# A change to a kernel

A Trainium2 kernel in raw Bass. Each change is traced through the code before it is run; then its result is given, and at the end why.

## The inputs

The reference program's inputs, by name, type and shape:

~~~text
x: float32 [32, 256, 512]
adj: float32 [32, 256, 256]
L0_gnn_router_w: float32 [512, 4]
L0_gnn_router_b: float32 [4]
L0_gnn_expert_w: float32 [4, 512, 512]
L0_gnn_bn_gamma: float32 [4, 512]
L0_gnn_bn_beta: float32 [4, 512]
L1_gnn_Wq: float32 [512, 512]
L1_gnn_Wk: float32 [512, 512]
L1_gnn_Wv: float32 [512, 512]
L1_gnn_Wo: float32 [512, 512]
~~~

## The kernel

This version passes the check below. Parts that the changes do not touch are left out, as marked.

~~~python
from contextlib import ExitStack
import concourse.bass as bass
from concourse import mybir
F32 = mybir.dt.float32
F32R = mybir.dt.float32r
BF16 = mybir.dt.bfloat16
F16 = mybir.dt.float16
U32 = mybir.dt.uint32
ALU = mybir.AluOpType
ACT = mybir.ActivationFunctionType
AX_X = mybir.AxisListType.X
P = 128
B = 32
N = 256
D = 512
E = 4
H = 16
HD = D // H
NT = N // P
KT = D // P
HPT = P // HD
PAIRS = B // 2
SCALE = float(D) ** -0.5
LN_EPS = 1e-5
BN_EPS = 1e-5
BIG = 3.0e38
HALF = KT // 2
VW = 3 * HD + 2
LEAD = 4
FIRST = 4
HILO = ((0, 0), (0, 1), (1, 0))
def build(nc, x, adj, adj_t, router_w, router_b, expert_w, gamma, beta, attn_w, out):
    with ExitStack() as ctx:
        def sem(name):
            return ctx.enter_context(nc.semaphore(name))
        scratch = nc.dram_tensor("out_t_scratch", (B, P, KT * N), F32, kind="Internal").ap()
        x_rows = x.rearrange("b (t p) d -> b p t d", p=P)
        out_rows = out.rearrange("b (t p) d -> b p t d", p=P)
        adj_rows = adj.rearrange("b (t p) m -> b p t m", p=P)
        adj_t_rows = adj_t.rearrange("b (t p) n -> b p t n", p=P)
        expert_rows = expert_w.rearrange("e (k p) d -> e p k d", p=P)
        attn_rows = attn_w.rearrange("w (k p) d -> (w k) p d", p=P)
        def sb(name, shape, dt=F32, stack=ctx):
            return stack.enter_context(nc.sbuf_tensor(name, shape, dt))
        attn_hi = sb("attn_hi", [P, 4 * KT, D], F32R)
        with nc.sbuf_tensor("raw_w", [P, E * KT, D], F32) as raw_w:
            pass
        attn_lo = sb("attn_lo", [P, 4 * KT, D], F32R)
        ident = sb("ident", [P, P])
        ident16 = sb("ident16", [P, P], F16)
        neg_half = sb("neg_half", [P, 2])
        out_moments = sb("out_moments", [P, B, KT, 6])
        top1_row = sb("top1_row", [1, B])
        bn_apply = sb("bn_apply", [P, 2, B, KT])
        def ps(name, shape, dt=F32, stack=ctx):
            return stack.enter_context(nc.psum_tensor(name, shape, dt))
        ident_zero = sem("ident_zero")
        ident_ready = sem("ident_ready")
        small_landed = sem("small_landed")
        raw_w_landed = [sem(f"raw_w_landed{e}") for e in range(E)]
        expert_hi_ready = sem("expert_hi_ready")
        expert_lo_ready = sem("expert_lo_ready")
        pads_ready = sem("pads_ready")
        x_landed = [sem(f"x_landed{u}") for u in range(2)]
        adj_t_landed = [sem(f"adj_t_landed{u}") for u in range(2)]
        attn_raw_landed = sem("attn_raw_landed")
        attn_hi_ready = sem("attn_hi_ready")
        attn_lo_ready = sem("attn_lo_ready")
        partials_ready = sem("partials_ready")
        moments_ready = sem("moments_ready")
        pool_step = sem("pool_step")
        ln_ready = sem("ln_ready")
        h_ready = sem("h_ready")
        ht_in_psum = sem("ht_in_psum")
        ht_hi_ready = sem("ht_hi_ready")
        ht_lo_ready = sem("ht_lo_ready")
        logits_in_psum = sem("logits_in_psum")
        logits_ready = sem("logits_ready")
        best_ready = sem("best_ready")
        index_ready = sem("index_ready")
        support_in_psum = sem("support_in_psum")
        support_hi_ready = sem("support_hi_ready")
        support_lo_ready = sem("support_lo_ready")
        adj_hi_ready = sem("adj_hi_ready")
        adj_ready = sem("adj_ready")
        out_in_psum = sem("out_in_psum")
        out_t_ready = sem("out_t_ready")
        out_moments_ready = sem("out_moments_ready")
        out_t_stored = [sem(f"out_t_stored{u}") for u in range(2)]
        top1_ready = sem("top1_ready")
        top1_spread = sem("top1_spread")
        bn_step = sem("bn_step")
        bn_var_ready = sem("bn_var_ready")
        bn_inv_step = sem("bn_inv_step")
        bn_ready = sem("bn_ready")
        def wait_past(eng, which, value):
            if not isinstance(value, int) or value > 0:
                eng.wait_ge(which, value)
        waits_passed = sem("waits_passed")
        def wait_alone(eng, which, value):
            eng.wait_ge(which, value)
            eng.sem_inc(waits_passed, 1)
        with ExitStack() as one:
# ... lines 104 to 121 left out
            best = sb("best", [1, 8], F32, one)
            index = sb("index", [1, 2, 8], U32, one)
            support_hl = sb("support_hl", [P, 2, NT, D], F32R, one)
            out_t = sb("out_t", [P, 2, KT, N], F32, one)
            ones_row = sb("ones_row", [1, P], F32, one)
            x_flat = x_in[:].rearrange("p u t d -> p (u t d)")
            taken = [0]
            def tmp(*shape):
                size = 1
                for s in shape:
                    size *= s
                taken[0] += size
                names = " ".join("abcd"[:len(shape)])
                return x_flat[:, taken[0] - size:taken[0]].rearrange(f"p ({names}) -> p {names}", **dict(zip("abcd", shape)))
# ... lines 136 to 148 left out
            ps_ht = ps("ps_ht", [P, KT, N], F32, one)
            ps_support = ps("ps_support", [P, NT, D], F32, one)
            ps_out = ps("ps_out", [P, KT, N], F32, one)
            ps_small = ps("ps_small", [P, 512], F32, one)
            block = one.enter_context(nc.Block())
            @block.sync
            def _(sp):
                def load_x(i, u):
                    sp.dma_start(x_in[:, u], x_rows[2 * i + u]).then_inc(x_landed[u], 16)
                def load_adj(i, u):
                    sp.dma_start(adj_t_in[:, u], adj_t_rows[2 * i + u]).then_inc(adj_t_landed[u], 16)
# ... lines 160 to 173 left out
                def pair(i, last):
                    wait_past(sp, attn_lo_ready, i)
                    sp.dma_start(attn_raw[:], attn_rows[i]).then_inc(attn_raw_landed, 16)
                    for u in range(2):
                        b = 2 * i + u
                        if not last:
                            sp.wait_ge(adj_ready, b + 1)
                            load_adj(i + 1, u)
                        if not last and u == 0:
                            sp.wait_ge(h_ready, b + 2)
                            load_x(i + 1, 1)
                        if u == 1 and (not isinstance(i, int) or i < PAIRS - 2):
                            sp.wait_ge(h_ready, b + 2)
                            load_x(i + 2, 0)
                        sp.wait_ge(out_t_ready, b + 1)
                        sp.dma_start(scratch[b], out_t[:, u].rearrange("p k n -> p (k n)")).then_inc(out_t_stored[u], 16)
# ... lines 190 to 197 left out
            def _(pool):
# ... lines 199 to 207 left out
                def normaliser(i, u):
                    b = 2 * i + u
                    wait_past(pool, ln_ready, b)
                    wait_alone(pool, moments_ready, b + 1)
                    pool.tensor_scalar(ln_tmp[:, 0], moments[:, u, :, 1], LN_EPS, 1.0, ALU.add, ALU.mult)
                    pool.tensor_scalar(ln_tmp[:, 1], moments[:, u, :, 0], -1.0, 1.0, ALU.mult, ALU.mult).then_inc(pool_step, 1)
                    pool.wait_ge(pool_step, 2 * b + 1)
                    pool.tensor_tensor(ln_scale[:, u], ln_tmp[:, 0], neg_half[:], ALU.pow).then_inc(pool_step, 1)
                    pool.wait_ge(pool_step, 2 * b + 2)
                    pool.tensor_tensor(ln_shift[:, u], ln_tmp[:, 1], ln_scale[:, u], ALU.mult).then_inc(ln_ready, 1)
                def split_adj(i, u):
                    b = 2 * i + u
                    wait_alone(pool, adj_t_landed[u], 16 * (i + 1))
                    pool.tensor_copy(adj_t_hl[:, u, 0], adj_t_in[:, u]).then_inc(adj_hi_ready, 1)
                    pool.wait_ge(adj_hi_ready, b + 1)
                    pool.tensor_tensor(adj_t_hl[:, u, 1], adj_t_in[:, u], adj_t_hl[:, u, 0].bitcast(F32),
                                       ALU.subtract).then_inc(adj_ready, 1)
                def split_attn(i):
                    wait_alone(pool, attn_raw_landed, 16 * (i + 1))
                    pool.tensor_copy(attn_hi[:, i], attn_raw[:]).then_inc(attn_hi_ready, 1)
                    pool.wait_ge(attn_hi_ready, i + 1)
                    pool.tensor_tensor(attn_lo[:, i], attn_raw[:], attn_hi[:, i].bitcast(F32),
                                       ALU.subtract).then_inc(attn_lo_ready, 1)
                normaliser(0, 0)
                normaliser(0, 1)
                split_adj(0, 0)
                split_adj(0, 1)
                def pair(i, last):
                    for u in range(2):
                        b = 2 * i + u
                        if not last:
                            normaliser(i + 1, u)
                        if u == 0:
                            split_attn(i)
                        if not last:
                            wait_alone(pool, out_in_psum, b + 1)
                            split_adj(i + 1, u)
                pair(0, False)
                with pool.Fori(1, PAIRS - 1) as i:
                    pair(i, False)
                pair(PAIRS - 1, True)
                pool.wait_ge(bn_var_ready, 1)
                pool.tensor_tensor(einv, evar, bn_half[:], ALU.pow).then_inc(bn_inv_step, 1)
            @block.scalar
            def _(act):
                def split_expert(e):
                    act.wait_ge(raw_w_landed[e], 16)
                    for k in range(KT * e, KT * (e + 1)):
                        act.activation(expert_hi[:, k], raw_w[:, k], ACT.Copy).then_inc(expert_hi_ready, 1)
                def normalise(i, u):
                    act.wait_ge(ln_ready, 2 * i + u + 1)
                    for t in range(NT):
                        op = act.activation(h[:, u, t], x_in[:, u, t], ACT.Relu, bias=ln_shift[:, u, t:t + 1],
                                            scale=ln_scale[:, u, t:t + 1])
                    op.then_inc(h_ready, 1)
                def ht_high(i, u):
                    act.wait_ge(ht_in_psum, 2 * i + u + 1)
                    for k in range(KT):
                        act.activation(ht_hl[:, u, 0, k], ps_ht[:, k], ACT.Copy,
                                       accum_out=h_sum[:, u, k:k + 1]).then_inc(ht_hi_ready, 1)
                normalise(0, 0)
                split_expert(0)
                ht_high(0, 0)
                normalise(0, 1)
                for e in range(1, E):
                    split_expert(e)
                def pair(i, last):
                    for u in range(2):
                        b = 2 * i + u
                        ni, nu = (i, 1) if u == 0 else (i + 1, 0)
                        more = u == 0 or not last
                        wait_past(act, out_in_psum, b)
                        for t in range(NT):
                            act.wait_ge(support_in_psum, NT * b + t + 1)
                            act.activation(support_hl[:, 0, t], ps_support[:, t], ACT.Copy).then_inc(support_hi_ready, 1)
                        if more:
                            ht_high(ni, nu)
                        if not last:
                            normalise(i + 1, u)
                        act.wait_ge(out_in_psum, b + 1)
                        wait_past(act, out_t_stored[u], 16 * i)
                        act.activation(out_t[:, u], ps_out[:], ACT.Copy).then_inc(out_t_ready, 1)
                pair(0, False)
                with act.Fori(1, PAIRS - 1) as i:
                    pair(i, False)
                pair(PAIRS - 1, True)
            @block.vector
            def _(dve):
                def row_moments(i, u):
                    wait_past(dve, moments_ready, 2 * i + u)
                    dve.wait_ge(x_landed[u], 16 * (i + 1))
                    for t in range(NT):
                        op = dve.bn_stats(partials[:, t], x_in[:, u, t])
                    op.then_inc(partials_ready, 1)
                    wait_alone(dve, partials_ready, 2 * i + u + 1)
                    for t in range(NT):
                        op = dve.bn_aggr(moments[:, u, t], partials[:, t])
                    op.then_inc(moments_ready, 1)
                def ht_low(i, u):
                    for k in range(0, KT, HALF):
                        dve.wait_ge(ht_hi_ready, KT * (2 * i + u) + k + HALF)
                        dve.tensor_tensor(ht_hl[:, u, 1, k:k + HALF], ps_ht[:, k:k + HALF],
                                          ht_hl[:, u, 0, k:k + HALF].bitcast(F32), ALU.subtract).then_inc(ht_lo_ready, 1)
                def choose(i, u):
                    b = 2 * i + u
                    wait_past(dve, index_ready, b)
                    dve.wait_ge(logits_in_psum, b + 1)
                    dve.scalar_tensor_tensor(out=logits[0:1, 0:E], in0=ps_small[0:1, 0:E], scalar=1.0 / N,
                                             in1=router_bias[:], op0=ALU.mult, op1=ALU.add).then_inc(logits_ready, 1)
                    wait_alone(dve, logits_ready, b + 1)
                    dve.max(best[:], logits[:]).then_inc(best_ready, 1)
                    wait_alone(dve, best_ready, b + 1)
                    dve.max_index(index[:, u], best[:], logits[:]).then_inc(index_ready, 1)
                    dve.wait_ge(index_ready, b + 1)
                    dve.tensor_copy(top1_row[0:1, bass.ds(b, 1)], index[:, u, 0:1]).then_inc(top1_ready, 1)
                step = [0]
                def then(op):
                    step[0] += 1
                    op.then_inc(bn_step, 1)
                    dve.wait_ge(bn_step, step[0])
                def count_graphs():
                    dve.wait_ge(top1_spread, 1)
                    then(dve.tensor_copy(top1_all, ps_small[:, 0:B]))
                    for e in range(E):
                        op = dve.tensor_scalar(onehot[:, e], top1_all, float(e), None, ALU.is_equal)
                    then(op)
                    then(dve.tensor_reduce(ecount, onehot, AX_X, ALU.add))
                    then(dve.tensor_scalar(ecount, ecount, float(N), 1.0, ALU.mult, ALU.max))
                    then(dve.reciprocal(ecount, ecount))
                dve.memset(logits[:], -BIG)
                dve.memset(ones_row[:], 1.0).then_inc(pads_ready, 1)
                dve.wait_ge(pads_ready, 1)
                dve.wait_ge(small_landed, 64)
                row_moments(0, 0)
                row_moments(0, 1)
                ht_low(0, 0)
                for k in range(KT * E):
                    dve.wait_ge(expert_hi_ready, k + 1)
                    dve.tensor_tensor(expert_lo[:, k], raw_w[:, k], expert_hi[:, k].bitcast(F32),
                                      ALU.subtract).then_inc(expert_lo_ready, 1)
                choose(0, 0)
                def pair(i, last):
                    for u in range(2):
                        b = 2 * i + u
                        ni, nu = (i, 1) if u == 0 else (i + 1, 0)
                        more = u == 0 or not last
                        for t in range(NT):
                            dve.wait_ge(support_hi_ready, NT * b + t + 1)
                            dve.tensor_tensor(support_hl[:, 1, t], ps_support[:, t], support_hl[:, 0, t].bitcast(F32),
                                              ALU.subtract).then_inc(support_lo_ready, 1)
                            if t == 0 and not last:
                                row_moments(i + 1, u)
                        if more:
                            ht_low(ni, nu)
                            choose(ni, nu)
                        else:
                            count_graphs()
                        dve.wait_ge(out_t_ready, b + 1)
                        for k in range(KT):
                            op = dve.bn_stats(out_moments[:, b, k], out_t[:, u, k])
                        op.then_inc(out_moments_ready, 1)
                pair(0, False)
                with dve.Fori(1, PAIRS - 1) as i:
                    pair(i, False)
                pair(PAIRS - 1, True)
                dve.wait_ge(out_moments_ready, B)
                m = out_moments[:].rearrange("p b k s -> p s k b")
                half = float(N // 2)
                dve.tensor_tensor(gtmp[:, 0], m[:, 1], m[:, 1], ALU.mult)
                dve.tensor_tensor(gtmp[:, 1], m[:, 4], m[:, 4], ALU.mult)
                then(dve.tensor_tensor(gsum[:, 0], m[:, 1], m[:, 4], ALU.add))
                then(dve.tensor_tensor(gtmp[:, 0], gtmp[:, 0], gtmp[:, 1], ALU.add))
                then(dve.tensor_tensor(gsum[:, 1], m[:, 2], m[:, 5], ALU.add))
                dve.tensor_scalar(gsum[:, 0], gsum[:, 0], half, None, ALU.mult)
                then(dve.scalar_tensor_tensor(out=gsum[:, 1], in0=gtmp[:, 0], scalar=half, in1=gsum[:, 1],
                                              op0=ALU.mult, op1=ALU.add))
                mask = onehot.unsqueeze(2).to_broadcast([P, E, KT, B])
                for s in range(2):
                    then(dve.tensor_tensor(pick, gsum[:, s].unsqueeze(1).to_broadcast([P, E, KT, B]), mask, ALU.mult))
                    then(dve.tensor_reduce(esum[:, s], pick, AX_X, ALU.add))
                for s in range(2):
                    then(dve.tensor_tensor(emean[:, s], esum[:, s], ecount.unsqueeze(2).to_broadcast([P, E, KT]), ALU.mult))
                then(dve.tensor_tensor(etmp, emean[:, 0], emean[:, 0], ALU.mult))
                then(dve.tensor_tensor(evar, emean[:, 1], etmp, ALU.subtract))
                dve.tensor_scalar(evar, evar, BN_EPS, None, ALU.add).then_inc(bn_var_ready, 1)
                dve.wait_ge(bn_inv_step, 1)
                then(dve.tensor_tensor(eab[:, 0], einv, bn_gb[:, 0], ALU.mult))
                then(dve.tensor_tensor(etmp, emean[:, 0], eab[:, 0], ALU.mult))
                then(dve.tensor_tensor(eab[:, 1], bn_gb[:, 1], etmp, ALU.subtract))
                for s in range(2):
                    pv = pick.rearrange("p e k b -> p (e k b)").rearrange("p (b k e) -> p b k e", b=B, k=KT)
                    then(dve.tensor_tensor(pv, onehot.rearrange("p e b -> p b e").unsqueeze(2).to_broadcast([P, B, KT, E]),
                                           eab[:, s].rearrange("p e k -> p k e").unsqueeze(1).to_broadcast([P, B, KT, E]), ALU.mult))
                    then(dve.tensor_reduce(bn_apply[:, s], pv, AX_X, ALU.add))
            @block.tensor
            def _(pe):
                chosen = pe.alloc_register("chosen_expert")
                def transpose_h(i, u):
                    b = 2 * i + u
                    pe.wait_ge(h_ready, b + 1)
                    wait_past(pe, ht_lo_ready, KT // HALF * b)
                    for k in range(KT):
                        for t in range(NT):
                            op = pe.transpose(ps_ht[:, k, t * P:(t + 1) * P], h[:, u, t, k * P:(k + 1) * P], ident[:])
                    op.then_inc(ht_in_psum, 1)
                def route(i, u):
                    b = 2 * i + u
                    pe.wait_ge(ht_hi_ready, KT * (b + 1))
                    wait_past(pe, index_ready, b)
                    for k in range(KT):
                        op = pe.matmul(ps_small[0:1, 0:E], h_sum[:, u, k:k + 1], router[:, k], start=(k == 0), stop=(k == KT - 1))
                    op.then_inc(logits_in_psum, 1)
                def support(i, u, t, w):
                    b = 2 * i + u
                    wait_past(pe, support_lo_ready, NT * b)
                    for n, (s, m) in enumerate(HILO):
                        if (s, m) == (1, 0):
                            pe.wait_ge(ht_lo_ready, KT // HALF * (b + 1))
                        for k in range(KT):
                            weights = (expert_hi, expert_lo)[m]
                            op = pe.matmul(ps_support[:, t], ht_hl[:, u, s, k, t * P:(t + 1) * P],
                                           weights[:, bass.ds(w + k, 1), :].rearrange("p o d -> p (o d)"),
                                           start=(n == 0 and k == 0), stop=(n == 2 and k == KT - 1))
                    op.then_inc(support_in_psum, 1)
                def aggregate(i, u, tiles):
                    b = 2 * i + u
                    if tiles[0] == 0:
                        pe.wait_ge(adj_ready, b + 1)
                        wait_past(pe, out_t_ready, b)
                    for t in range(NT):
                        if tiles[0] == 0:
                            pe.wait_ge(support_lo_ready, NT * b + t + 1)
                        for k in tiles:
                            for n, (s, m) in enumerate(HILO):
                                op = pe.matmul(ps_out[:, k], support_hl[:, s, t, k * P:(k + 1) * P], adj_t_hl[:, u, m, t],
                                               start=(n == 0 and t == 0), stop=(n == 2 and t == NT - 1))
                    if tiles[0] == 1:
                        op.then_inc(out_in_psum, 1)
                pe.wait_ge(ident_ready, 1)
                transpose_h(0, 0)
                pe.wait_ge(small_landed, 64)
                route(0, 0)
                pe.wait_ge(expert_lo_ready, KT * E)
                def pair(i, last):
                    for u in range(2):
                        b = 2 * i + u
                        ni, nu = (i, 1) if u == 0 else (i + 1, 0)
                        more = u == 0 or not last
                        wait_alone(pe, index_ready, b + 1)
                        pe.reg_load(chosen, index[0:1, u, 0:1])
                        w = pe.snap(chosen, min_val=0, max_val=E - 1) * KT
                        support(i, u, 0, w)
                        support(i, u, 1, w)
                        if more:
                            transpose_h(ni, nu)
                        if not more:
                            pe.wait_ge(top1_ready, B)
                            pe.matmul(ps_small[:, 0:B], ones_row[:], top1_row[:], start=True, stop=True).then_inc(top1_spread, 1)
                        aggregate(i, u, (0, HALF))
                        if more:
                            route(ni, nu)
                        aggregate(i, u, (1, HALF + 1))
                pair(0, False)
                with pe.Fori(1, PAIRS - 1) as i:
                    pair(i, False)
                pair(PAIRS - 1, True)
        phase_two(nc, ctx, wait_alone, wait_past, x_rows, adj_rows, scratch, out_rows, attn_hi, attn_lo, ident, ident16, neg_half, bn_apply)
EARLY, MID, LATE = 0.0, 0.25, 0.5
AT_Y = 4 + MID
AT_QK3 = (5 + MID, 6 + MID)
AT_NORM = (5 + LATE, 5 + LATE)
AT_H = (7 + MID, 7 + LATE)
AT_QK = {0: (8 + LATE, 9 + LATE), 1: (13 + LATE, 14 + MID), 2: (15 + MID, 16 + MID)}
AT_V = {0: (10 + MID, 11 + MID), 1: (12 + MID, 12 + MID)}
AT_O = (13 + EARLY, 17 + EARLY)
OUT = {"qk3": (6 + EARLY, 6 + MID), "h0": (7 + EARLY, 7 + MID), "h1": (7 + MID, 7 + LATE),
       "qk0": (9 + EARLY, 9 + MID), "v0": (11 + EARLY, 11 + MID), "v1": (12 + EARLY, 12 + MID), "o0": (13 + EARLY, 13 + EARLY),
       "qk1": (14 + EARLY, 14 + MID), "qk2": (16 + EARLY, 16 + MID), "o1": (17 + EARLY, 17 + EARLY)}
GATHER_LATER = (5,)
AT_PROJECT = {0: (17 + LATE, 18 + MID), 1: (18 + MID, 19 + MID)}
AT_BIAS = 17
AT_APPLY = 18
QK_BANK = (1, 1, 0, 0)
H_BANK = (1, 0)
def phase_two(nc, ctx, wait_alone, wait_past, x_rows, adj_rows, scratch, out_rows, attn_hi, attn_lo, ident, ident16,
              neg_half, bn_apply):
    def sem(name):
        return ctx.enter_context(nc.semaphore(name))
    def sb(name, shape, dt=F32):
        return ctx.enter_context(nc.sbuf_tensor(name, shape, dt))
    def ps(name, shape, dt=F32):
        return ctx.enter_context(nc.psum_tensor(name, shape, dt))
    x_in = sb("x2_in", [P, 2, NT, D])
    y = sb("y", [P, 2, KT, N])
    adj_in = sb("adj_in", [P, NT, N])
    bias = sb("bias", [P, 2, NT, N])
    scale_shift = sb("scale_shift", [P, 2, KT])
    x1 = sb("x1", [P, 2, NT, D])
    partials = sb("partials2", [P, NT, 6])
    moments = sb("moments2", [P, NT, 2])
    ln_tmp = sb("ln_tmp2", [P, 2, NT])
    ln_scale = sb("ln_scale2", [P, NT])
    ln_shift = sb("ln_shift2", [P, NT])
    h2 = sb("h2", [P, NT, D])
    h2t = sb("h2t", [P, 2, KT, N], F32R)
    q = sb("q", [P, 2, 2, KT, N], F32R)
    k_ = sb("k", [P, 2, 2, KT, N], F32R)
    v = sb("v", [P, 2, NT, H, VW], BF16)
    v_rest = sb("v_rest", [P, NT, D])
    a = sb("a", [P, 2, NT, N])
    least = sb("least", [P, 4, NT])
    nonzero = sb("nonzero", [P, 2, NT, H])
    prob = sb("prob", [P, 4, NT, N])
    prob16 = sb("prob16", [P, 4, 2, NT, N], F16)
    pt = sb("pt", [P, 2, 2, NT, N], F16)
    o_raw = sb("o_raw", [P, NT, 2, HD])
    row_sum = sb("row_sum", [P, NT, 2])
    row_scale = sb("row_scale", [P, NT, 2])
    o = sb("o", [P, NT, H, HD])
    ot = sb("ot", [P, 2, KT, N], F32R)
    result = sb("result", [P, 2, NT, D])
    ps_g = ps("ps_g", [P, 2, 512])
    ps_s = ps("ps_s", [P, 2, NT, N])
# ... lines 531 to 574 left out
    def head_at(i, u, h, last):
        if h < 0 or (h >= H and last):
            return None
        if h < H:
            return i, u, h
        return (i, 1, h - H) if u == 0 else (i + 1, 0, h - H)
    def nxt(i, u):
        return (i, 1) if u == 0 else (i + 1, 0)
    def run(eng, slot):
        def pair(i, last):
            for u in range(2):
                for s in range(FIRST, FIRST + H):
                    slot(i, u, s, last and u == 1, last)
        for s in range(-LEAD, FIRST):
            slot(0, 0, s, False, False)
        pair(0, False)
        with eng.Fori(1, PAIRS - 1) as i:
            pair(i, False)
        pair(PAIRS - 1, True)
    block = ctx.enter_context(nc.Block())
    @block.sync
    def _(sp):
        def load(i, u):
            b = 2 * i + u
            sp.dma_start(y[:, u].rearrange("p k n -> p (k n)"), scratch[b]).then_inc(landed[u], 16)
            sp.dma_start(x_in[:, u], x_rows[b]).then_inc(landed[u], 16)
        def load_adj(i, u):
            sp.dma_start(adj_in[:], adj_rows[2 * i + u]).then_inc(adj_landed, 16)
# ... lines 603 to 607 left out
        def pair(i, last):
            for u in range(2):
                b = 2 * i + u
                if not last:
                    sp.wait_ge(x1_ready, NT * (b + 1))
                    load(i + 1, u)
                    sp.wait_ge(bias_ready, b + 2)
                    load_adj(i + 1, u)
                for t in range(NT):
                    sp.wait_ge(result_ready, NT * b + t + 1)
                    sp.dma_start(out_rows[b][:, t], result[:, u, t]).then_inc(stored[u], 16)
# ... lines 619 to 625 left out
    def _(pool):
        def double_adj(i, u):
            b = 2 * i + u
            pool.wait_ge(adj_landed, 16 * (b + 1))
            pool.tensor_tensor(bias[:, u], adj_in[:], adj_in[:], ALU.add).then_inc(bias_ready, 1)
        def apply_bn(i, u):
            b = 2 * i + u
            wait_past(pool, y_ready, b)
            pool.tensor_copy(scale_shift[:], bn_apply[:, :, bass.ds(b, 1)].rearrange("p s o k -> p s (o k)")
                             ).then_inc(scale_shift_ready, 1)
            wait_alone(pool, scale_shift_ready, b + 1)
            wait_alone(pool, landed[u], 32 * (i + 1))
            for k in range(KT):
                op = pool.tensor_scalar(y[:, u, k], y[:, u, k], scale_shift[:, 0, k:k + 1], scale_shift[:, 1, k:k + 1],
                                        ALU.mult, ALU.add)
            op.then_inc(y_ready, 1)
        def normaliser(i, u):
            b = 2 * i + u
            for t in range(NT):
                wait_past(pool, h2_ready[t], b)
            wait_alone(pool, moments_ready, b + 1)
            pool.tensor_scalar(ln_tmp[:, 0], moments[:, :, 1], LN_EPS, 1.0, ALU.add, ALU.mult)
            pool.tensor_scalar(ln_tmp[:, 1], moments[:, :, 0], -1.0, 1.0, ALU.mult, ALU.mult).then_inc(pool_step, 1)
            pool.wait_ge(pool_step, 2 * b + 1)
            pool.tensor_tensor(ln_scale[:], ln_tmp[:, 0], neg_half[:], ALU.pow).then_inc(pool_step, 1)
            pool.wait_ge(pool_step, 2 * b + 2)
            pool.tensor_tensor(ln_shift[:], ln_tmp[:, 1], ln_scale[:], ALU.mult).then_inc(ln_ready, 1)
        def split_v(i, u, t):
            n = NT * (2 * i + u) + t + 1
            rest = v_rest[:, t].rearrange("p (h d) -> p h d", h=H)
            wait_alone(pool, v_rest_ready, n)
            pool.tensor_copy(v[:, u, t, :, HD:2 * HD], rest).then_inc(v2_ready, 1)
            pool.wait_ge(v2_ready, n)
            pool.tensor_tensor(v[:, u, t, :, 2 * HD:3 * HD], rest, v[:, u, t, :, HD:2 * HD],
                               ALU.subtract).then_inc(v3_ready, 1)
        def split_prob(i, u, h):
            g = H * (2 * i + u) + h
            wait_past(pool, pt_in_psum, g - 3)
            wait_alone(pool, exp_ready, g + 1)
            pool.tensor_scalar(prob16[:, h % 4, 0], prob[:, h % 4], 1.0, 1.0, ALU.mult, ALU.mult).then_inc(p_hi_ready, 1)
            pool.wait_ge(p_hi_ready, g + 1)
            pool.tensor_tensor(prob16[:, h % 4, 1], prob[:, h % 4], prob16[:, h % 4, 0], ALU.subtract).then_inc(p_lo_ready, 1)
        double_adj(0, 0)
        apply_bn(0, 0)
# ... lines 670 to 678 left out
        def slot(i, u, s, last, last_pair):
            ni, nu = nxt(i, u)
            if s == AT_Y - MID + 1 and not last:
                normaliser(ni, nu)
            if not last:
                for t in range(NT):
                    if s == AT_V[t][1] - MID + 1:
                        split_v(ni, nu, t)
            if s == AT_BIAS and not last_pair:
                pool.wait_ge(biased_ready, H * (2 * i + u + 1))
                double_adj(i + 1, u)
            if s == AT_APPLY and not last_pair:
                apply_bn(i + 1, u)
            if head := head_at(i, u, s + LEAD, last):
# ... lines 693 to 695 left out
    def _(act):
        def normalise(i, u):
            b = 2 * i + u
            wait_past(act, h2t_in_psum, 2 * b)
            act.wait_ge(ln_ready, b + 1)
            act.activation(h2[:, 0], x1[:, u, 0], ACT.Relu, bias=ln_shift[:, 0:1], scale=ln_scale[:, 0:1]
                           ).then_inc(h2_ready[0], 1)
        def h2t_high(i, u, half):
            act.wait_ge(h2t_in_psum, 2 * (2 * i + u) + half + 1)
            act.activation(h2t[:, 0, 2 * half:2 * half + 2], ps_g[:, H_BANK[half]], ACT.Relu).then_inc(h2t_hi_ready, 1)
        def qk_high(i, u, t):
            act.wait_ge(qk_in_psum, KT * (2 * i + u) + t + 1)
            act.activation(q[:, u, 0, t], ps_g[:, QK_BANK[t], 0:N], ACT.Copy, scale=SCALE)
            act.activation(k_[:, u, 0, t], ps_g[:, QK_BANK[t], N:2 * N], ACT.Copy).then_inc(qk_hi_ready, 1)
        def v_high(i, u, t):
            act.wait_ge(v_in_psum, NT * (2 * i + u) + t + 1)
            act.activation(v[:, u, t, :, 0:HD], ps_g[:, t].rearrange("p (h d) -> p h d", h=H), ACT.Copy).then_inc(v1_ready, 1)
        def ot_high(i, u, half):
            b = 2 * i + u
            wait_past(act, projected, NT * b)
            act.wait_ge(ot_in_psum, 2 * b + half + 1)
            act.activation(ot[:, 0, 2 * half:2 * half + 2], ps_g[:, half], ACT.Copy).then_inc(ot_hi_ready, 1)
        def softmax_exp(i, u, h):
            g = H * (2 * i + u) + h
            wait_past(act, p_lo_ready, g - 3)
            act.wait_ge(biased_ready, g + 1)
            for t in range(NT):
                op = act.activation(prob[:, h % 4, t], a[:, h % 2, t], ACT.Exp, bias=least[:, h % 4, t:t + 1], scale=-1.0)
            op.then_inc(exp_ready, 1)
        def pt_out(i, u, h):
            g = H * (2 * i + u) + h
            wait_past(act, pv_in_psum, g - 1)
            act.wait_ge(pt_in_psum, g + 1)
            act.activation(pt[:, h % 2], ps_pt[:, h % 2], ACT.Copy).then_inc(pt_ready, 1)
        normalise(0, 0)
        for half in range(2):
# ... lines 732 to 737 left out
        def pieces(i, u, at, last):
            ni, nu = nxt(i, u)
            if at == AT_NORM[0] and not last:
                normalise(ni, nu)
            for half in range(2):
                if at == OUT[f"o{half}"][0]:
# ... lines 744 to 748 left out
            for half in range(2):
                if at == OUT[f"h{half}"][0]:
                    h2t_high(ni, nu, half)
            for t in AT_QK:
                if at == OUT[f"qk{t}"][0]:
                    qk_high(ni, nu, t)
            for t in AT_V:
                if at == OUT[f"v{t}"][0]:
                    v_high(ni, nu, t)
        def slot(i, u, s, last, last_pair):
            pieces(i, u, s + EARLY, last)
            if head := head_at(i, u, s + LEAD, last):
                softmax_exp(*head)
            pieces(i, u, s + MID, last)
            if head := head_at(i, u, s + 2, last):
                pt_out(*head)
            pieces(i, u, s + LATE, last)
        run(act, slot)
    @block.vector
    def _(dve):
        def residual_one(i, u):
            b = 2 * i + u
            dve.wait_ge(landed[u], 32 * (i + 1))
            for t in range(NT):
                dve.wait_ge(y_in_psum, NT * b + t + 1)
                dve.scalar_tensor_tensor(out=x1[:, u, t], in0=ps_g[:, t], scalar=0.0, in1=x_in[:, u, t],
                                         op0=ALU.max, op1=ALU.add).then_inc(x1_ready, 1)
        def row_moments(i, u):
            b = 2 * i + u
            wait_past(dve, moments_ready, b)
            wait_past(dve, ln_ready, b)
            dve.wait_ge(x1_ready, NT * (b + 1))
            for t in range(NT):
                op = dve.bn_stats(partials[:, t], x1[:, u, t])
            op.then_inc(partials_ready, 1)
            wait_alone(dve, partials_ready, b + 1)
            for t in range(NT):
                op = dve.bn_aggr(moments[:, t], partials[:, t])
            op.then_inc(moments_ready, 1)
        def normalise(i, u):
            b = 2 * i + u
            wait_past(dve, h2t_in_psum, 2 * b)
            dve.wait_ge(ln_ready, b + 1)
            dve.tensor_scalar(h2[:, 1], x1[:, u, 1], ln_scale[:, 1:2], ln_shift[:, 1:2], ALU.mult, ALU.add
                              ).then_inc(h2_ready[1], 1)
        def h2t_low(i, u, half):
            dve.wait_ge(h2t_hi_ready, 2 * (2 * i + u) + half + 1)
            dve.scalar_tensor_tensor(out=h2t[:, 1, 2 * half:2 * half + 2].rearrange("p k n -> p (k n)"),
                                     in0=ps_g[:, H_BANK[half]], scalar=0.0,
                                     in1=h2t[:, 0, 2 * half:2 * half + 2].rearrange("p k n -> p (k n)").bitcast(F32),
                                     op0=ALU.max, op1=ALU.subtract).then_inc(h2t_lo_ready, 1)
        def qk_low(i, u, t):
            dve.wait_ge(qk_hi_ready, KT * (2 * i + u) + t + 1)
            dve.scalar_tensor_tensor(out=q[:, u, 1, t], in0=ps_g[:, QK_BANK[t], 0:N], scalar=SCALE,
                                     in1=q[:, u, 0, t].bitcast(F32), op0=ALU.mult, op1=ALU.subtract)
            dve.tensor_tensor(k_[:, u, 1, t], ps_g[:, QK_BANK[t], N:2 * N], k_[:, u, 0, t].bitcast(F32),
                              ALU.subtract).then_inc(qk_lo_ready, 1)
        def v_remainder(i, u, t):
            dve.wait_ge(v1_ready, NT * (2 * i + u) + t + 1)
            dve.tensor_tensor(v_rest[:, t].rearrange("p (h d) -> p h d", h=H), ps_g[:, t].rearrange("p (h d) -> p h d", h=H),
                              v[:, u, t, :, 0:HD], ALU.subtract).then_inc(v_rest_ready, 1)
        def add_bias(i, u, h):
            g = H * (2 * i + u) + h
# ... lines 812 to 839 left out
        def ot_low(i, u, half):
            dve.wait_ge(ot_hi_ready, 2 * (2 * i + u) + half + 1)
            dve.tensor_tensor(ot[:, 1, 2 * half:2 * half + 2].rearrange("p k n -> p (k n)"), ps_g[:, half],
                              ot[:, 0, 2 * half:2 * half + 2].rearrange("p k n -> p (k n)").bitcast(F32),
                              ALU.subtract).then_inc(ot_lo_ready, 1)
        def residual_two(i, u, t):
            wait_past(dve, stored[u], 16 * NT * i)
            dve.wait_ge(projected, NT * (2 * i + u) + t + 1)
            dve.tensor_tensor(result[:, u, t], ps_g[:, t], x1[:, u, t], ALU.add).then_inc(result_ready, 1)
# ... lines 849 to 858 left out
        def pieces(i, u, at, last):
            ni, nu = nxt(i, u)
            if at == AT_NORM[1] and not last:
                normalise(ni, nu)
            for half in range(2):
                if at == OUT[f"o{half}"][1]:
# ... lines 865 to 872 left out
            for half in range(2):
                if at == OUT[f"h{half}"][1]:
                    h2t_low(ni, nu, half)
            for t in AT_QK:
                if at == OUT[f"qk{t}"][1]:
                    qk_low(ni, nu, t)
            for t in AT_V:
                if at == OUT[f"v{t}"][1]:
                    v_remainder(ni, nu, t)
        def slot(i, u, s, last, last_pair):
            pieces(i, u, s + EARLY, last)
            if s == AT_Y - MID and not last:
                residual_one(*nxt(i, u))
            if head := head_at(i, u, s + LEAD, last):
                add_bias(*head)
            if s == AT_Y - MID and not last:
                row_moments(*nxt(i, u))
            pieces(i, u, s + MID, last)
            pieces(i, u, s + LATE, last)
            for behind in range(2):
                if (head := head_at(i, u, s - behind, last)) and head[2] % 2 == 1 and behind == (head[2] in GATHER_LATER):
                    gather_two(head[0], head[1], head[2] // 2)
        run(dve, slot)
    @block.tensor
    def _(pe):
        def y_back(i, u):
            b = 2 * i + u
            pe.wait_ge(y_ready, b + 1)
            for t in range(NT):
                wait_past(pe, result_ready, NT * (b - 2) + t + 1)
                for k in range(KT):
                    op = pe.transpose(ps_g[:, t, k * P:(k + 1) * P], y[:, u, k, t * P:(t + 1) * P], ident[:])
                op.then_inc(y_in_psum, 1)
        def transpose_h2(i, u, half):
            b = 2 * i + u
            if half == 0:
                for t in range(NT):
                    pe.wait_ge(h2_ready[t], b + 1)
            else:
                wait_past(pe, qk_lo_ready, KT * b)
            for k in range(2 * half, 2 * half + 2):
                for t in range(NT):
                    c = k % 2 * N + t * P
                    op = pe.transpose(ps_g[:, H_BANK[half], c:c + P], h2[:, t, k * P:(k + 1) * P], ident[:])
            op.then_inc(h2t_in_psum, 1)
        def project_qk(i, u, t, w):
            b = 2 * i + u
            if w == 0 and t == 1:
                pe.wait_ge(v_rest_ready, NT * (b + 1))
            if w == 0 and t == 2:
                wait_past(pe, ot_lo_ready, 2 * b - 1)
            for half in range(2):
                if t == 0 and w == 0:
                    pe.wait_ge(h2t_lo_ready, 2 * b + half + 1)
                for s, m in HILO:
                    for k in range(2 * half, 2 * half + 2):
                        op = pe.matmul(ps_g[:, QK_BANK[t], w * N:(w + 1) * N],
                                       (attn_hi, attn_lo)[s][:, w * KT + k, t * P:(t + 1) * P], h2t[:, m, k],
                                       start=((s, m) == HILO[0] and k == 0), stop=((s, m) == HILO[2] and k == KT - 1))
            if w == 1:
                op.then_inc(qk_in_psum, 1)
        def last_qk(i, u, w, last):
            if w == 0 and last:
                pe.wait_ge(result_ready, NT * (2 * i + u))
            elif w == 0:
                pe.wait_ge(x1_ready, NT * (2 * i + u + 1) + 1)
            project_qk(i, u, KT - 1, w)
        def project_v(i, u, t, half):
            if half == 0 and t == 1:
                pe.wait_ge(qk_lo_ready, KT * (2 * i + u) + 1)
            for s, m in HILO:
                for k in range(2 * half, 2 * half + 2):
                    op = pe.matmul(ps_g[:, t], h2t[:, s, k, t * P:(t + 1) * P], (attn_hi, attn_lo)[m][:, 2 * KT + k],
                                   start=((s, m) == HILO[0] and k == 0), stop=((s, m) == HILO[2] and k == KT - 1))
            if half == 1:
                op.then_inc(v_in_psum, 1)
        def score(i, u, h):
            g = H * (2 * i + u) + h
            wait_past(pe, biased_ready, g - 1)
            pe.wait_ge(qk_lo_ready, KT * (2 * i + u) + h // HPT + 1)
            rows = slice(h % HPT * HD, h % HPT * HD + HD)
            for t in range(NT):
                for n, (s, m) in enumerate(HILO):
                    op = pe.matmul(ps_s[:, h % 2, t], q[rows, u, s, h // HPT, t * P:(t + 1) * P], k_[rows, u, m, h // HPT],
                                   start=(n == 0), stop=(n == 2))
            op.then_inc(scores_in_psum, 1)
        def transpose_prob(i, u, h):
            g = H * (2 * i + u) + h
            wait_past(pe, pt_ready, g - 1)
            pe.wait_ge(p_lo_ready, g + 1)
            for part in range(2):
                for m in range(NT):
                    for t in range(NT):
                        op = pe.transpose(ps_pt[:, h % 2, part, m, t * P:(t + 1) * P],
                                          prob16[:, h % 4, part, t, m * P:(m + 1) * P], ident16[:])
            op.then_inc(pt_in_psum, 1)
        def times_v(i, u, h):
# ... lines 970 to 976 left out
            for t in range(NT):
                c = (2 * t + h % 2) * VW
                for n, (part, m) in enumerate([(part, m) for part in range(2) for m in range(NT)]):
                    op = pe.matmul(ps_o[:, h // 2 % 2, c:c + VW], pt[:, h % 2, part, m, t * P:(t + 1) * P], v[:, u, m, h],
                                   start=(n == 0), stop=(n == 3))
            op.then_inc(pv_in_psum, 1)
        def transpose_o(i, u, half, last):
            b = 2 * i + u
            pe.wait_ge(o_ready, H // 2 * b + 4 * half + 4)
            if last and half == 0:
                pe.wait_ge(qk_lo_ready, KT * (b + 1))
            elif half == 0:
                pe.wait_ge(v_rest_ready, NT * (b + 1) + 1)
            elif not last:
                pe.wait_ge(qk_lo_ready, KT * (b + 1) + 2)
            flat = o[:].rearrange("p t h d -> p t (h d)")
# ... lines 993 to 997 left out
        def project_o(i, u, t, half, last):
            b = 2 * i + u
            if t == 0:
                pe.wait_ge(ot_lo_ready, 2 * b + half + 1)
            if t == 0 and half == 0 and not last:
                pe.wait_ge(qk_lo_ready, KT * (b + 1) + 3)
            for s, m in HILO:
                for k in range(2 * half, 2 * half + 2):
                    op = pe.matmul(ps_g[:, t], ot[:, s, k, t * P:(t + 1) * P], (attn_hi, attn_lo)[m][:, 3 * KT + k],
                                   start=((s, m) == HILO[0] and k == 0), stop=((s, m) == HILO[2] and k == KT - 1))
            if half == 1:
                op.then_inc(projected, 1)
# ... lines 1010 to 1021 left out
        def pieces(i, u, at, last):
            ni, nu = nxt(i, u)
            if at in AT_O:
                transpose_o(i, u, AT_O.index(at), last)
            if at in AT_QK3:
                last_qk(i, u, AT_QK3.index(at), last)
            for t in AT_PROJECT:
                for half in range(2):
# ... lines 1030 to 1033 left out
            if at == AT_Y:
                y_back(ni, nu)
            if at in AT_H:
                transpose_h2(ni, nu, AT_H.index(at))
            for t in AT_QK:
                if at in AT_QK[t]:
                    project_qk(ni, nu, t, AT_QK[t].index(at))
            for t in AT_V:
                for half in range(2):
                    if at == AT_V[t][half]:
                        project_v(ni, nu, t, half)
        def slot(i, u, s, last, last_pair):
            pieces(i, u, s + EARLY, last)
            if head := head_at(i, u, s + LEAD, last):
                score(*head)
            pieces(i, u, s + MID, last)
            if head := head_at(i, u, s, last):
                times_v(*head)
            if head := head_at(i, u, s + 2, last):
                transpose_prob(*head)
            pieces(i, u, s + LATE, last)
        run(pe, slot)
def kernel(**inputs):
# ... lines 1057 to 1059 left out
    def tiled(a):
        return a.reshape(E, KT, P).transpose(2, 0, 1)
# ... lines 1062 to 1074 left out
    args = [nc.dram_tensor(name, a.shape, mybir.dt.from_np(a.dtype), kind="ExternalInput").ap() for name, a in arrays.items()]
    out = nc.dram_tensor("out", (B, N, D), F32, kind="ExternalOutput").ap()
# ... lines 1077 to 1079 left out
~~~

## The check

Each version is built for the chip and then run in the instruction-level simulator with its race detector on. The run must end, and the outputs must be finite and agree with the reference within bounds. A version can fail by a data race, a semaphore race, a deadlock, NaN or inf, wrong values, a read of memory that it has not written, or a refusal by the build. The simulator fills memory that was never written with NaN and refuses most reads of bytes that still belong to an earlier tile. The race detector takes semaphore waits and drains, with what follows from them, as order. Queue order serves between TensorE's matmuls and transposes, except in the row-tile case below; on another engine it does not order a compute instruction's write after an earlier compute instruction's read, whatever the distance. It also counts as data races, when nothing orders them, two engines on one PSUM bank and 32-partition quadrant, reads included; two matmuls from different row tiles of one tiling mode into one bank and quadrant; and two Pool instructions in which different Q7 cores both read or both write the same 16 partitions, the cores being counted from each operand's start partition. A wait on an engine's compute instruction covers its earlier compute instructions. Most reads of SBUF or PSUM bytes last written under another tensor's name are refused, padding included.

## Change 1, to the kernel above

~~~diff
--- before.py
+++ after.py
@@ -28,6 +28,8 @@
 VW = 3 * HD + 2
 LEAD = 4
 FIRST = 4
+SUPPORT_PIECES = ((0, slice(0, D)), (1, slice(0, D // 2)), (1, slice(D // 2, D)))
+SP = len(SUPPORT_PIECES)
 HILO = ((0, 0), (0, 1), (1, 0))
 def build(nc, x, adj, adj_t, router_w, router_b, expert_w, gamma, beta, attn_w, out):
     with ExitStack() as ctx:
@@ -277,11 +279,12 @@
                         ni, nu = (i, 1) if u == 0 else (i + 1, 0)
                         more = u == 0 or not last
                         wait_past(act, out_in_psum, b)
-                        for t in range(NT):
+                        for n, (t, cols) in enumerate(SUPPORT_PIECES):
                             act.wait_ge(support_in_psum, NT * b + t + 1)
-                            act.activation(support_hl[:, 0, t], ps_support[:, t], ACT.Copy).then_inc(support_hi_ready, 1)
-                        if more:
-                            ht_high(ni, nu)
+                            act.activation(support_hl[:, 0, t, cols], ps_support[:, t, cols], ACT.Copy
+                                           ).then_inc(support_hi_ready, 1)
+                            if n == 0 and more:
+                                ht_high(ni, nu)
                         if not last:
                             normalise(i + 1, u)
                         act.wait_ge(out_in_psum, b + 1)
@@ -351,14 +354,15 @@
                         b = 2 * i + u
                         ni, nu = (i, 1) if u == 0 else (i + 1, 0)
                         more = u == 0 or not last
-                        for t in range(NT):
-                            dve.wait_ge(support_hi_ready, NT * b + t + 1)
-                            dve.tensor_tensor(support_hl[:, 1, t], ps_support[:, t], support_hl[:, 0, t].bitcast(F32),
-                                              ALU.subtract).then_inc(support_lo_ready, 1)
-                            if t == 0 and not last:
+                        for n, (t, cols) in enumerate(SUPPORT_PIECES):
+                            dve.wait_ge(support_hi_ready, SP * b + n + 1)
+                            dve.tensor_tensor(support_hl[:, 1, t, cols], ps_support[:, t, cols],
+                                              support_hl[:, 0, t, cols].bitcast(F32), ALU.subtract).then_inc(support_lo_ready, 1)
+                            if n == 0 and not last:
                                 row_moments(i + 1, u)
+                            if n == 0 and more:
+                                ht_low(ni, nu)
                         if more:
-                            ht_low(ni, nu)
                             choose(ni, nu)
                         else:
                             count_graphs()
@@ -410,6 +414,9 @@
                         for t in range(NT):
                             op = pe.transpose(ps_ht[:, k, t * P:(t + 1) * P], h[:, u, t, k * P:(k + 1) * P], ident[:])
                     op.then_inc(ht_in_psum, 1)
+                def take_index(i, u):
+                    wait_alone(pe, index_ready, 2 * i + u + 1)
+                    pe.reg_load(chosen, index[0:1, u, 0:1])
                 def route(i, u):
                     b = 2 * i + u
                     pe.wait_ge(ht_hi_ready, KT * (b + 1))
@@ -419,7 +426,7 @@
                     op.then_inc(logits_in_psum, 1)
                 def support(i, u, t, w):
                     b = 2 * i + u
-                    wait_past(pe, support_lo_ready, NT * b)
+                    wait_past(pe, support_lo_ready, SP * b)
                     for n, (s, m) in enumerate(HILO):
                         if (s, m) == (1, 0):
                             pe.wait_ge(ht_lo_ready, KT // HALF * (b + 1))
@@ -435,9 +442,9 @@
                         pe.wait_ge(adj_ready, b + 1)
                         wait_past(pe, out_t_ready, b)
                     for t in range(NT):
-                        if tiles[0] == 0:
-                            pe.wait_ge(support_lo_ready, NT * b + t + 1)
                         for k in tiles:
+                            if tiles[0] == 0:
+                                pe.wait_ge(support_lo_ready, SP * b + (1 if t == 0 else 2 + k // HALF))
                             for n, (s, m) in enumerate(HILO):
                                 op = pe.matmul(ps_out[:, k], support_hl[:, s, t, k * P:(k + 1) * P], adj_t_hl[:, u, m, t],
                                                start=(n == 0 and t == 0), stop=(n == 2 and t == NT - 1))
@@ -448,24 +455,25 @@
                 pe.wait_ge(small_landed, 64)
                 route(0, 0)
                 pe.wait_ge(expert_lo_ready, KT * E)
+                take_index(0, 0)
                 def pair(i, last):
                     for u in range(2):
                         b = 2 * i + u
                         ni, nu = (i, 1) if u == 0 else (i + 1, 0)
                         more = u == 0 or not last
-                        wait_alone(pe, index_ready, b + 1)
-                        pe.reg_load(chosen, index[0:1, u, 0:1])
                         w = pe.snap(chosen, min_val=0, max_val=E - 1) * KT
                         support(i, u, 0, w)
+                        if more:
+                            transpose_h(ni, nu)
                         support(i, u, 1, w)
                         if more:
-                            transpose_h(ni, nu)
-                        if not more:
+                            route(ni, nu)
+                        else:
                             pe.wait_ge(top1_ready, B)
                             pe.matmul(ps_small[:, 0:B], ones_row[:], top1_row[:], start=True, stop=True).then_inc(top1_spread, 1)
                         aggregate(i, u, (0, HALF))
                         if more:
-                            route(ni, nu)
+                            take_index(ni, nu)
                         aggregate(i, u, (1, HALF + 1))
                 pair(0, False)
                 with pe.Fori(1, PAIRS - 1) as i:
~~~

### Trace

1. The hunks, in order.
- Constants: `SUPPORT_PIECES` has three entries, (0, 0:512), (1, 0:256) and (1, 256:512), and `SP` = 3.
- ACT pair: the copy `ps_support` -> `support_hl[:, 0]` goes by piece. `support_hi_ready` now rises 3 per graph, and `ht_high` moves to after piece 0.
- DVE pair: the low part goes by piece with `support_lo_ready` at 3 per graph, and `ht_low` moves to after piece 0.
- PE `take_index`: a new helper with the `index_ready` wait and `reg_load`.
- PE `support`: its wait on `support_lo_ready` is rescaled to `SP * b`.
- PE `aggregate`: the waits move inside the k loop.
- PE pair: `transpose_h` goes between the two supports, `route` goes before the first aggregate, and `take_index` goes between the aggregates.

2. ACT counts. PE increments `support_in_psum` once per `support(i, u, t, w)`, so 2 per graph. ACT waits `NT * b + t + 1`: for b=0 the values are 1, 2, 2; for b=5 they are 11, 12, 12; for b=31 they are 63, 64, 64. These match. Overwriting `support_hl[:, 0]` of the previous graph is covered by `wait_past(act, out_in_psum, b)`, which follows the last aggregate of b-1.

3. DVE counts. `SP * b + n + 1` gives 1, 2, 3 for b=0; 16, 17, 18 for b=5; 94, 95, 96 for b=31. ACT increments at the end of each piece, so each wait is met exactly when the matching ACT piece completes. The bytes of `support_hl[:, 0, t, cols]` being subtracted are written by then.

4. Which PSUM banks do the pieces touch? `ps_support` is [P, 2, 512] F32, so 2048 bytes per t: one whole bank for each t. With `ps_ht` 2, `ps_support` 2, `ps_out` 2 and `ps_small` 1, seven banks are in use, each tensor a whole number of banks. Pieces 1 and 2 are the lower and upper 1 KiB of the same bank, on all 128 partitions. So they share all four quadrants.

5. Can ACT and DVE be on that bank together? For b=0, ACT issues piece 1, reading `ps_support[:, 1, 0:256]`, and raises `support_hi_ready` to 2. Then it issues piece 2, whose only wait is `act.wait_ge(support_in_psum, 2)`, already met for piece 1. It reads `ps_support[:, 1, 256:512]`. DVE, after piece 0, `row_moments(1, 0)` and `ht_low(0, 1)`, waits `support_hi_ready` >= 2 and reads `ps_support[:, 1, 0:256]` as `in0`. Nothing makes DVE wait for 3 before this read, and nothing makes ACT wait for `support_lo_ready` before piece 2. The two reads are unordered. The PSUM page of the Trainium skill says two engines on the same bank and quadrant at once collide, ScalarE read with VectorE read included, even at disjoint columns. The check counts such reads as a race.

6. Could some other chain order them? ACT's waits between the increment to 2 and piece 2's read are none beyond `support_in_psum`. On the DVE side, `ht_low(0, 1)` waits `ht_hi_ready` 6 and 8, which ACT raises in `ht_high` before piece 1, so this says nothing of piece 2. `row_moments` waits on `x_landed` and its own semaphores; no ACT piece of this graph stands behind those. The pair repeats for b=5 (wait 17 against the increment to 18) and b=31 (95 against 96). In b=31 there is no `ht_high`, and the gap is just as open.

7. Does the passing code have the same pattern elsewhere? Its `support` used whole-bank units, so DVE read bank t while ACT moved to the other bank. `ht_low` waits for `k + HALF`: k=0,1 fill one 2 KiB bank and k=2,3 the other, so DVE starts a bank only once ACT has finished with it. The new split is the one place printed here where the handover is half a bank.

8. PE order and deadlock. For b=0: `support(0,0,0)`, then `transpose_h(0,1)` waits `h_ready` 2 (ACT's `normalise(0, 1)` in the prologue) and `ht_lo_ready` 2 (DVE's prologue `ht_low(0, 0)`). Then comes `support(0,0,1)`. `route(0,1)` waits `ht_hi_ready` 8, which ACT supplies after piece 0, needing only `ht_in_psum` 2. DVE's `choose(0, 1)` needs `logits_in_psum` 2, already issued before the aggregate. `take_index(0, 1)` waits `index_ready` 2; DVE reaches it after its three pieces, none of which needs an aggregate of this graph. No cycle appears. At b=31 `more` is false, `route` and `take_index` are absent, and `top1_ready` 32 comes from `choose` of graph 31 during trip 30.

9. Does the early `ht_high` overwrite data in use? Graph b+1 uses slot `nu`, last read by `support` and `route` of b-1. These are earlier on PE than `transpose_h` of b+1, whose `ht_in_psum` both ACT and DVE follow. `support(b, 1)` reads the other slot. The `ps_ht` banks differ from the `ps_support` banks.

10. `aggregate` waits. For b=0, tiles (0, 2): t=0 waits 1 twice; t=1 waits 2 for k=0 and 3 for k=2. Columns 0:128 lie in piece 1 and 256:384 in piece 2. Tiles (1, 3) come later with the count at 3 already. `support` of b+1 waits `3 * (b + 1)` before overwriting either bank, which covers both engines' reads.

11. Register and index. `take_index(0, 0)` loads before the pair, and each trip snaps before its supports, then reloads after them. The load for b+1 reads slot `nu` behind `index_ready` b+2. DVE rewrites that slot only after `logits_in_psum` of b+3, issued later on PE. `route` of b+1 keeps `index_ready` >= b+1, protecting `ps_small` and the previous logits read.

12. Weighing. Counts, buffer reuse and progress close on printed lines. The finding in steps 5 and 6 does not: DVE's read of the first half of bank `ps_support[:, 1]` and ACT's read of its second half are unordered in every graph, from b=0 on. The values would likely be right in simulation, but the detector is expected to report the PSUM bank conflict. The left-out lines (phase two's partly hidden helpers included) have no bearing on it. The forecast is a data race of the PSUM bank kind.

Verdict before the run: it fails with a data race (chance of passing: 4 in 100).

### Result

The version failed with a data race.

~~~text
PsumBankConflict: PSUM bank conflict (core 0): DVE READ(ps_support) and the earlier Activation READ(ps_support) both use PSUM bank 3, partitions 0-31, and nothing orders them: the earlier instruction is Activation instruction #31 and engine DVE is only synchronized with Activation instructions through #30.
Prior Instruction I-378 : ACT Activation wait:S[support_in_psum]>=2 out=[dt.float32r@support_hl_set+768:[[2048, 128], [1, 256]]] in=[dt.float32@ps_support_set+768:[[1024, 128], [1, 256]], 0, 1, 0] func=ActivationFunctionType.Copy  update:S[support_hi_ready]++1
Current Instruction I-579 : DVE TensorTensor wait:S[support_hi_ready]>=2 out=[dt.float32r@support_hl_set+1536:[[2048, 128], [1, 256]]] in=[dt.float32@ps_support_set+512:[[1024, 128], [1, 256]], dt.float32@support_hl_set+512:[[2048, 128], [1, 256]]] op=AluOpType.subtract  update:S[support_lo_ready]++1
~~~

## Trying a fix

Step 5 found this. I-579 is DVE's subtraction for piece 1, waiting `support_hi_ready` >= 2; I-378 is ACT's piece 2 copy, Activation instruction #31, while DVE is covered only through #30. Both read PSUM bank 3. DVE must wait for both pieces.

~~~diff
--- before.py
+++ after.py
@@ -356,5 +356,5 @@
                         more = u == 0 or not last
                         for n, (t, cols) in enumerate(SUPPORT_PIECES):
-                            dve.wait_ge(support_hi_ready, SP * b + n + 1)
+                            dve.wait_ge(support_hi_ready, SP * b + (1 if t == 0 else SP))
                             dve.tensor_tensor(support_hl[:, 1, t, cols], ps_support[:, t, cols],
                                               support_hl[:, 0, t, cols].bitcast(F32), ALU.subtract).then_inc(support_lo_ready, 1)
~~~

DVE now waits for 3b+1 on the first bank and 3b+3 for both pieces of the second, so every ACT read of a bank precedes DVE's. ACT's pieces need neither the low parts nor this graph's aggregate, so no cycle is added. The three low increments and PE's counts stay as they were. The remaining risk is a fault the first one hid, for instance in the register reload across the loop; the printed orders there look sound. Chance of passing: 89 in 100.

The patched version passed the check.

The run confirms that the half-bank handover was the fault and that no second one stood behind it in the simulator; the patched version was not run on a chip. The patch cures: both DVE halves follow both ACT reads. It gives up the overlap of DVE's first half with ACT's second, which one bank does not allow. The try's "DVE must wait for both pieces" names one of two orders: a wait by ACT for `support_lo_ready` >= `SP * b + 2` before its piece 2 would also separate the two reads. No wait names ACT's middle increment, `SP * b + 2`, any more. DVE's split and the aggregate's finer waits stay. No other printed place needs mending.

## Why change 1 failed

Two engines' reads of one PSUM bank and 32-partition quadrant need an order between them, whichever columns they take. The rule comes from the check and from the PSUM page of the Trainium skill. Before the change, one ACT copy and one increment covered a whole bank.

A run on a chip can go wrong if the reads overlap: the page measured `PSUM_COLLISION` for that pair of reads, with mostly wrong data. This kernel on a chip: not run.

The trace in hindsight. The forecast was right, by the right cause. Step 5 decided it: "Nothing makes DVE wait for 3 before this read". Step 6 matters as much, since it excludes an ordering through `ht_hi_ready` 6 and 8.

The pass of the patched version, which keeps the PE reordering, `take_index` and the `SP` waits on `support_lo_ready`, supports steps 8 to 11 in the simulator. Step 12's expectation of right values in the failing version was a guess: that version was not run to the end. No deciding step rested on left-out lines, except that for b=0 the loads behind the `x_landed` wait of `row_moments` in step 6 are left out.

To carry over. When a handover between two engines is split into finer pieces, check every later access of the producer to the same PSUM bank and quadrant: either the consumer waits for it, or it waits for the consumer. Disjoint columns do not separate two accesses there, reads included.
